# A change to a kernel

A Trainium2 kernel in Tile for eight cores. Each change is traced through the code before it is run; then its result is given, and at the end why.

## The inputs

From the reference program:

~~~python
kernel_name = 'mk_adj_preln_d2_adj_512_28f7ba'
~~~

The reference program's inputs, by name, type and shape, before any split over the cores:

~~~text
x: bfloat16 [128, 128, 512]
adj: bfloat16 [128, 128]
L0_gnn_b: bfloat16 [128]
L1_gnn_Wq: bfloat16 [512, 512]
L1_gnn_bq: bfloat16 [512]
L1_gnn_Wk: bfloat16 [512, 512]
L1_gnn_bk: bfloat16 [512]
L1_gnn_Wv: bfloat16 [512, 512]
L1_gnn_bv: bfloat16 [512]
~~~

## The kernel

This version passes the check below.

~~~python
from concourse import bass, mybir
from concourse.libnrt import get_dma_mask_from_physical, logical_to_physical_core_id
from concourse.masks import make_identity
BF = mybir.dt.bfloat16
F32 = mybir.dt.float32
I32 = mybir.dt.int32
ACT = mybir.ActivationFunctionType
ALU = mybir.AluOpType
AX = mybir.AxisListType
ENG = mybir.EngineType
NCORES = 8
NB = 16
NBATCH = 128
N = 128
D = 512
H = 8
GROUPS = [1, 1, 2, 2, 2, 2, 2, 1, 1, 1, 1]
CHUNKS = (
    [(b, 2, 0, D) for b in range(0, 6, 2)]
    + [(b, 1, 0, D) for b in range(6, 10)]
    + [(b, 1, c, D // 2) for b in range(10, NB) for c in (0, D // 2)]
)
NCH = len(CHUNKS)
TAIL = 13
RUNS = [(b, ch) for b, ch, c0, _ in CHUNKS if c0 == 0]
SAFE_LO, SAFE_HI = 1e-28, 1e28
EPS = 1e-5
def input_shard_spec():
    return {}
def kernel(tc, ins, outs):
    nc = tc.nc
    x, adj = ins["x"], ins["adj"]
    out = outs[0]
    pid = nc.sync.partition_id()
    const_cm = tc.sbuf_pool(name="const", bufs=1)
    const = const_cm.__enter__()
    adj_sb = const.tile([N, N], BF, name="adj_sb")
    wq = const.tile([128, 4, D], BF, name="wq")
    wk = const.tile([128, 4, D], BF, name="wk")
    wv = const.tile([128, 4, D], BF, name="wv")
    rows = const.tile([16, 128], BF, name="rows")
    bvb = const.tile([128, D], BF, name="bvb")
    ident = const.tile([128, 128], BF, name="ident")
    eps = const.tile([128, 1], F32, name="eps")
    adjT = const.tile([128, 128], BF, name="adjT")
    adjT0 = const.tile([128, 128], BF, name="adjT0")
    diag = const.tile([128, 128], BF, name="diag")
    maskT = const.tile([128, 128], BF, name="maskT")
    bias = const.tile([128, 16], F32, name="bias")
    warm = const.tile([128, 512], BF, name="warm")
    recs = const.tile([128, NB, H], F32, name="recs")
    ok = const.tile([128, NB * H], F32, name="ok")
    okc = const.tile([128, 1], F32, name="okc")
    flags = const.tile([128, NCORES], F32, name="flags")
    bq3 = bias[:, 0:4].rearrange("p (m o) -> p m o", o=1)
    bk3 = bias[:, 4:8].rearrange("p (m o) -> p m o", o=1)
    maskT3 = maskT[:].rearrange("p (o i) -> p o i", o=1).broadcast_to([128, 4, 128])
    bvb3 = bvb[:].rearrange("p (h d) -> p h d", h=H)
    with (
        tc.sbuf_pool(name="big", bufs=1) as big,
        tc.sbuf_pool(name="work", bufs=3) as work,
        tc.sbuf_pool(name="grp", bufs=2) as grp,
        tc.psum_pool(name="pmm", bufs=8) as pmm,
    ):
        xall = big.tile([N, NB, D], BF, name="xall")
        recv = [big.tile([N, NCORES - 1, ch, w], BF, name=f"recv{c}") for c, (_, ch, _, w) in enumerate(CHUNKS)]
        def load_x(b, ch):
            nc.sync.dma_start(
                out=xall[:, b : b + ch, :],
                in_=x[bass.ds(pid * ch + b * NCORES, ch), :, :].rearrange("b n d -> n b d"),
            )
        nc.scalar.preload_act_table_set("natural_log_exp_and_others")
        nc.vector.memset(warm[:], 0.0)
        nc.vector.memset(eps[:], EPS)
        nc.vector.memset(rows[:], 0.0)
        nc.vector.memset(flags[:], 1.0)
        def load_x1(b):
            row = x[bass.ds(pid * RUNS[0][1] + b, 1), :, :]
            nc.sync.dma_start(out=xall[:, b, :], in_=row.rearrange("o n d -> (o n) d"))
        wq_in = ins["L1_gnn_Wq"][:, :].rearrange("(k p) n -> p k n", p=128)
        nc.scalar.dma_start(out=wq[:, 0:2, :], in_=wq_in[:, 0:2, :])
        load_x1(0)
        nc.scalar.dma_start(out=adj_sb[:], in_=adj[:, :])
        nc.scalar.dma_start(out=rows[0:4, :], in_=ins["L1_gnn_bq"][:].rearrange("(m p) -> m p", p=128))
        nc.scalar.dma_start(out=rows[4:8, :], in_=ins["L1_gnn_bk"][:].rearrange("(m p) -> m p", p=128))
        nc.scalar.dma_start(out=rows[8:9, :], in_=ins["L0_gnn_b"][:].rearrange("(m p) -> m p", p=128))
        nc.sync.dma_start(out=wq[:, 2:4, :], in_=wq_in[:, 2:4, :])
        load_x1(1)
        nc.sync.dma_start(out=wk[:], in_=ins["L1_gnn_Wk"][:, :].rearrange("(k p) n -> p k n", p=128))
        nc.sync.dma_start(out=wv[:], in_=ins["L1_gnn_Wv"][:, :].rearrange("(k p) n -> p k n", p=128))
        load_x(*RUNS[1])
        nc.sync.dma_start(out=bvb[:], in_=ins["L1_gnn_bv"][:].rearrange("(o n) -> o n", o=1).broadcast_to([128, D]))
        for run in RUNS[2:]:
            load_x(*run)
        make_identity(nc, ident[:])
        xlast = const.tile([128, D], F32, name="xlast")
        vts = []
        for i in range(3):
            vt = const.tile([128, H, 65], BF, name=f"vt{i}")
            nc.gpsimd.memset(vt[:, :, 64:65], 1.0)
            vts.append(vt)
        rmax = const.tile([128, NB], F32, name="rmax")
        rl0 = const.tile([128, NB], F32, name="rl0")
        rstd = const.tile([128, NB], F32, name="rstd")
        nbias = const.tile([128, NB], F32, name="nbias")
        bounds, b0 = [], 0
        for G in GROUPS:
            bounds.append((b0, G))
            b0 += G
        after = [None, None]
        oc_tiles, pms, hs, hTs = {}, {}, {}, {}
        def norm(b0, G):
            st = grp.tile([128, 2, 6], F32, name="st", tag="st")
            mv = grp.tile([128, 2, 2], F32, name="mv", tag="mv")
            sl = slice(b0, b0 + G)
            for i in range(G):
                nc.vector.bn_stats(st[:, i, :], xall[:, b0 + i, :])
                nc.vector.bn_aggr(mv[:, i, :], st[:, i, :])
            lnv = grp.tile([128, 2], F32, name="lnv", tag="lnv")
            nc.scalar.activation(lnv[:, 0:G], mv[:, 0:G, 1], ACT.Ln, bias=eps[:])
            nc.scalar.activation(rstd[:, sl], lnv[:, 0:G], ACT.Exp, scale=-0.5)
            if b0 == 0:
                y = hs[0] = work.tile([128, D], BF, name="h", tag="h", bufs=6)
                nc.vector.tensor_scalar(y[:], xall[:, 0, :], mv[:, 0, 0:1], 0.0, ALU.subtract, ALU.max)
                return nc.vector.tensor_scalar(diag[:], ident[:], rstd[:, 0:1], None, ALU.mult)
            done = nc.vector.scalar_tensor_tensor(nbias[:, sl], mv[:, 0:G, 0], -1.0, rstd[:, sl], ALU.mult, ALU.mult)
            for b in range(b0, b0 + G):
                h = hs[b] = work.tile([128, D], BF, name="h", tag="h", bufs=6)
                nc.scalar.activation(
                    h[:], xall[:, b, :], ACT.Relu, bias=nbias[:, b : b + 1], scale=rstd[:, b : b + 1]
                )
            return done
        def trans_first(hT):
            h = hs[0]
            for half in range(2):
                t = pmm.tile([128, 2, 128], F32, name="t", tag="mm")
                for k in range(2):
                    kk = 2 * half + k
                    nc.tensor.matmul(t[:, k, :], h[:, kk * 128 : (kk + 1) * 128], diag[:], start=True, stop=True)
                if half == 0:
                    after[1] = nc.vector.tensor_copy(hT[:, 0:2, 0, :], t[:])
                else:
                    after[0] = nc.scalar.activation(hT[:, 2:4, 0, :], t[:], ACT.Copy)
        def trans(b, hT, i):
            t = pmm.tile([128, 4, 128], BF, name="t", tag="mm")
            for k in range(4):
                nc.tensor.transpose(t[:, k, :], hs[b][:, k * 128 : (k + 1) * 128], ident[:])
            after[0] = nc.scalar.activation(hT[:, :, i, :], t[:], ACT.Copy)
            local(b, adjT)
        def local(b, adjT):
            h = hs.pop(b)
            a = pmm.tile([128, D], F32, name="a", tag="mm")
            nc.tensor.matmul(a[:], adjT[:], h[:], start=True, stop=True)
            nc.vector.reduce_max(rmax[:, b : b + 1], a[:], AX.X)
            nc.vector.tensor_scalar(rl0[:, b : b + 1], rmax[:, b : b + 1], bias[:, 8:9], 0.0, ALU.add, ALU.max)
        def qk(b0, hT, G, last=False, mid=None):
            qT = grp.tile([128, 4, G, 128], BF, name="qT", tag=f"qT{G}")
            kT = grp.tile([128, 4, G, 128], BF, name="kT", tag=f"kT{G}")
            per = 4 // G
            for mb in range(G):
                for w, dst, b3, bc in ((wq, qT, bq3, 0), (wk, kT, bk3, 4)):
                    ms = list(range(mb * per, mb * per + per))
                    on_dve = dst is qT and G == 1 and not last and (b0 >= TAIL or b0 < 2)
                    parts = [ms]
                    if last:
                        parts = [ms[0:2], ms[2:4]] if dst is qT else [ms[0:2], ms[2:3], ms[3:4]]
                    for part in parts:
                        p = pmm.tile([128, len(part), G, 128], F32, name="p", tag="mm")
                        for mi, m in enumerate(part):
                            for k in range(4):
                                nc.tensor.matmul(
                                    p[:, mi, :, :],
                                    w[:, k, m * 128 : (m + 1) * 128],
                                    hT[:, k, :, :],
                                    start=k == 0,
                                    stop=k == 3,
                                )
                        if mid is not None and mid[0] == (bc, part[-1]):
                            mid[1]()
                        if on_dve:
                            nc.vector.tensor_tensor(
                                dst[:, part[0] : part[-1] + 1].rearrange("p m g n -> p m (g n)"),
                                p[:].rearrange("p m g n -> p m (g n)"),
                                b3[:, part[0] : part[-1] + 1, :].broadcast_to([128, len(part), G * 128]),
                                ALU.add,
                            )
                            continue
                        if dst is kT:
                            nc.scalar.activation(dst[:, part[0] : part[-1] + 1], p[:], ACT.Copy)
                            continue
                        for mi, m in enumerate(part):
                            nc.scalar.activation(dst[:, m], p[:, mi], ACT.Identity, bias=bias[:, m : m + 1])
            return qT, kT
        def vproj(b, i, hT):
            v = vts[b % 3]
            p = pmm.tile([128, H, 64], F32, name="pv", tag="mm")
            for k in range(4):
                nc.tensor.matmul(p[:], hT[:, k, i, :], wv[:, k, :], start=k == 0, stop=k == 3)
            if b == NB - 1:
                nc.scalar.activation(v[:, :, 0:64], p[:], ACT.Copy)
            else:
                after[1] = nc.vector.tensor_tensor(v[:, :, 0:64], p[:], bvb3, ALU.add)
        def scores(b, i, qT, kT):
            pr = work.tile([128, 4, 2, 128], BF, name="pr", tag="pr")
            pm = work.tile([128, 4, 2, 128], BF, name="pm", tag="pm")
            def masked(ms):
                n = 2 * (ms.stop - ms.start)
                nc.vector.tensor_tensor(
                    pm[:, ms].rearrange("p m e i -> p (m e) i"),
                    pr[:, ms].rearrange("p m e i -> p (m e) i"),
                    maskT[:].rearrange("p (o i) -> p o i", o=1).broadcast_to([128, n, 128]),
                    ALU.mult,
                )
            parts = [slice(0, 4)] if b < NB - 1 else [slice(0, 2), slice(2, 4)]
            with tc.high_priority():
                ss = []
                for ms in parts:
                    se = [pmm.tile([128, ms.stop - ms.start, 128], F32, name=f"s{e}", tag="mm") for e in range(2)]
                    ss.append(se)
                    for m in range(ms.start, ms.stop):
                        for e in range(2):
                            r = slice(64 * e, 64 * e + 64)
                            nc.tensor.matmul(
                                se[e][:, m - ms.start, :], kT[r, m, i, :], qT[r, m, i, :], start=True, stop=True
                            )
                for ms, se in zip(parts, ss):
                    for e in range(2):
                        nc.scalar.activation(pr[:, ms, e, :], se[e][:], ACT.Exp, scale=0.125)
                    masked(ms)
            if b == NB - 1:
                xr = xlast
            else:
                xr = work.tile([128, D], F32, name="xr", tag="xr")
                nc.gpsimd.tensor_scalar(xr[:], xall[:, b, :], rl0[:, b : b + 1], None, ALU.add)
            pms[b] = pm, xr
        def weighted(b):
            pm, xr = pms.pop(b)
            v = vts[b % 3]
            r = max(r for r in RUNS if r[0] <= b)
            j = b - r[0]
            if j == 0:
                oc_tiles[r[0]] = work.tile([128, 2, D], BF, name="oc", tag="oc")
            oc = oc_tiles[r[0]]
            mine = [c for c, ch in enumerate(CHUNKS) if ch[0] == r[0]]
            on = work.tile([128, D], F32, name="on", tag="on")
            os = []
            for half in range(2):
                o = pmm.tile([128, 4, 65], F32, name="o", tag="mm")
                os.append(o)
                for hh in range(4):
                    hd = half * 4 + hh
                    nc.tensor.matmul(o[:, hh, :], pm[:, hd // 2, hd % 2, :], v[:, hd, :], start=True, stop=True)
            rcs = [recs[:, b, half * 4 : half * 4 + 4] for half in range(2)]
            for half in range(2):
                nc.vector.reciprocal(rcs[half], os[half][:, :, 64])
            for half in range(2):
                cs = slice(half * 256, half * 256 + 256)
                nc.vector.tensor_tensor(
                    on[:, cs].rearrange("p (h d) -> p h d", h=4),
                    os[half][:, :, 0:64],
                    rcs[half].rearrange("p (h o) -> p h o", o=1).broadcast_to([128, 4, 64]),
                    ALU.mult,
                )
                if b == NB - 1:
                    nc.vector.scalar_tensor_tensor(
                        oc[:, j, cs], on[:, cs], rl0[:, b : b + 1], xr[:, cs], ALU.add, ALU.add
                    )
                elif len(mine) > 1:
                    nc.gpsimd.tensor_tensor(oc[:, j, cs], on[:, cs], xr[:, cs], ALU.add)
            if len(mine) == 1:
                nc.gpsimd.tensor_tensor(oc[:, j, :], on[:], xr[:], ALU.add)
            if j == r[1] - 1:
                exchange(mine, b == NB - 1)
        def send(cc, arm, dst, src, sem):
            rank = arm.logical % NCORES
            ph0 = logical_to_physical_core_id(arm.logical - rank, arm.node_id_4, trn_type="TRN2")
            cc.remote_dma(
                dst,
                src,
                remote_sem=sem,
                pid=ph0 % 8,
                routing_id=arm.pa.rid,
                dma_engine_mask=get_dma_mask_from_physical(arm.pa.phys, ph0),
            )
        def exchange(cs, final):
            b, ch = CHUNKS[cs[0]][0:2]
            oc, r0 = oc_tiles[b], b * NCORES
            nc.sync.dma_start(out=out[r0 : r0 + ch, :, :].rearrange("j n d -> n j d"), in_=oc[:, 0:ch, :])
            if final:
                safety()
            for arm in tc.SwitchCoreId([ENG.Pool, ENG.SP]):
                rank = arm.logical % NCORES
                if rank == 0 and cs[0] == 0:
                    cc.wait_entry_barrier(synchronizes=[])
                for c in cs:
                    _, _, c0, w = CHUNKS[c]
                    cols = slice(c0, c0 + w)
                    if rank == 0:
                        cc.wait_inc(cc.sems[c], recv_total, acquire=[recv[c][:]])
                        nc.sync.dma_start(
                            out=out[r0 + ch : r0 + ch * NCORES, :, cols].rearrange("j n d -> n j d"),
                            in_=recv[c][:].rearrange("p s j d -> p (s j) d"),
                        )
                    else:
                        send(cc, arm, recv[c][:, rank - 1, :, :], oc[:, 0:ch, cols], cc.sems[c])
                if final:
                    if rank == 0:
                        cc.wait_inc(cc.sems[NCH], recv_total, acquire=[flags[:]])
                    else:
                        send(cc, arm, flags[:, rank : rank + 1], okc[:], cc.sems[NCH])
        def safety():
            okc2 = const.tile([128, 2], F32, name="okc2")
            for n, (lo, hi) in enumerate(((0, TAIL), (TAIL, NB))):
                rall = recs[:, lo:hi, :].rearrange("p b h -> p (b h)")
                okn = ok[:, lo * H : hi * H]
                nc.vector.tensor_scalar(okn, rall, 1.0 / SAFE_HI, None, ALU.is_ge)
                nc.vector.scalar_tensor_tensor(okn, rall, 1.0 / SAFE_LO, okn, ALU.is_le, ALU.mult)
                nc.vector.tensor_reduce(okc2[:, n : n + 1], okn, AX.X, ALU.min)
            nc.vector.tensor_tensor(okc[:], okc2[:, 0:1], okc2[:, 1:2], ALU.mult)
        recv_total = 3 * 16 + 4 * 8
        with (
            tc.collective(
                replica_groups=[list(range(NCORES))],
                shared_outs=[r[:] for r in recv] + [flags[:]],
                sems=NCH + 1,
            ) as cc,
            tc.manual_schedule(engines={ENG.PE, ENG.SP}),
        ):
            wp = pmm.tile([128, 512], F32, name="wp", tag="mm")
            for _ in range(13):
                nc.tensor.matmul(wp[:], warm[:, 0:128], warm[:], start=True, stop=True)
            norm(*bounds[0])
            def setup():
                tp = pmm.tile([128, 512], BF, name="tp", tag="mm")
                nc.tensor.transpose(tp[:, 0:128], adj_sb[:], ident[:])
                nc.tensor.transpose(tp[:, 128:144], rows[:], ident[0:16, 0:16])
                with tc.issue_after(normed[1].ins):
                    nc.vector.tensor_copy(bias[:], tp[:, 128:144])
                    nc.vector.tensor_copy(adjT[:], tp[:, 0:128])
                    nc.vector.tensor_scalar(maskT[:], tp[:, 0:128], 0.0, None, ALU.not_equal)
                nc.gpsimd.tensor_scalar(adjT0[:], adjT[:], rstd[:, 0:1], None, ALU.mult)
            normed = [2, None]
            def ahead(g):
                while normed[0] < len(bounds) and bounds[normed[0]][0] < sum(bounds[g]) + 3:
                    with tc.issue_after(after[0].ins):
                        if g == 0:
                            with tc.issue_after(normed[1].ins):
                                norm(*bounds[normed[0]])
                        else:
                            with tc.issue_after(after[1].ins):
                                norm(*bounds[normed[0]])
                    normed[0] += 1
            def new_hT(g):
                G = bounds[g][1]
                hTs[g] = grp.tile([128, 4, G, 128], BF, name="hT", tag=f"hT{G}")
            new_hT(0)
            trans_first(hTs[0])
            with tc.issue_after(after[0].ins), tc.issue_after(after[1].ins):
                normed[1] = norm(*bounds[1])
            for g, (b0, G) in enumerate(bounds):
                hT = hTs.pop(g)
                last = b0 == NB - 1
                mid = ((0, 3), setup) if g == 0 else None
                pend = [b for b in (b0 - 2, b0 - 1) if b in pms]
                if last:
                    mid = (4, 1), lambda: (vproj(b0, 0, hT), weighted(pend.pop()))
                elif G == 2 and len(pend) == 2:
                    mid = (4, 1), lambda: weighted(pend.pop(0))
                qT, kT = qk(b0, hT, G, last, mid)
                if b0 == 8:
                    nc.gpsimd.tensor_tensor(xlast[:], xall[:, NB - 1, :], bvb[:], ALU.add)
                nxt = []
                if g + 1 < len(bounds):
                    new_hT(g + 1)
                    nxt = [(bounds[g + 1][0] + i, hTs[g + 1], i) for i in range(bounds[g + 1][1])]
                if len(pend) == 1 and not last:
                    weighted(pend.pop())
                if g == 0:
                    trans(*nxt.pop())
                    local(0, adjT0)
                if not last:
                    vproj(b0, 0, hT)
                if pend:
                    weighted(pend.pop(0))
                if G == 1:
                    for a in nxt:
                        trans(*a)
                    if pend:
                        weighted(pend.pop(0))
                    scores(b0, 0, qT, kT)
                else:
                    if len(nxt) > 1:
                        trans(*nxt.pop(0))
                    vproj(b0 + 1, 1, hT)
                    for a in nxt:
                        trans(*a)
                    scores(b0, 0, qT, kT)
                    scores(b0 + 1, 1, qT, kT)
                ahead(g)
            weighted(NB - 1)
            fl = const.tile([128, NCORES], F32, name="fl")
            nc.vector.tensor_tensor(fl[:], flags[:], okc[:].broadcast_to([128, NCORES]), ALU.mult)
            fb = const.tile([128, NCORES], BF, name="fb")
            nc.vector.tensor_copy(fb[:], fl[:])
            ones = const.tile([128, 1], BF, name="ones")
            nc.vector.memset(ones[:], 1.0)
            fp = pmm.tile([128, 512], F32, name="fp", tag="mm")
            nc.tensor.matmul(fp[0:1, 0:NCORES], ones[:], fb[:], start=True, stop=True)
            fsum = const.tile([1, 1], F32, name="fsum")
            nc.vector.reduce_sum(fsum[:], fp[0:1, 0:NCORES], AX.X)
            nit = const.tile([1, 1], I32, name="nit")
            nc.vector.tensor_scalar(nit[:], fsum[:], float(128 * NCORES), float(NBATCH), ALU.is_lt, ALU.mult)
    niter = nc.values_load(nit[0:1, 0:1], min_val=0, max_val=NBATCH)
    with (
        tc.sbuf_pool(name="fb", bufs=1) as sb,
        tc.psum_pool(name="fps", bufs=1) as pp,
    ):
        with tc.If(niter != 0), tc.For_i(0, NBATCH, 1) as it:
            xb = sb.tile([128, D], BF, name="xb")
            nc.sync.dma_start(out=xb[:], in_=x[bass.ds(it, 1), :, :].rearrange("o n d -> (o n) d"))
            st = sb.tile([128, 6], F32, name="st")
            mv = sb.tile([128, 2], F32, name="mv")
            nc.vector.bn_stats(st[:], xb[:])
            nc.vector.bn_aggr(mv[:], st[:])
            lnv = sb.tile([128, 1], F32, name="lnv")
            rs = sb.tile([128, 1], F32, name="rs")
            nb = sb.tile([128, 1], F32, name="nb")
            nc.scalar.activation(lnv[:], mv[:, 1:2], ACT.Ln, bias=eps[:])
            nc.scalar.activation(rs[:], lnv[:], ACT.Exp, scale=-0.5)
            nc.vector.scalar_tensor_tensor(nb[:], mv[:, 0:1], -1.0, rs[:], ALU.mult, ALU.mult)
            h = sb.tile([128, D], BF, name="h")
            nc.scalar.activation(h[:], xb[:], ACT.Relu, bias=nb[:], scale=rs[:])
            t = pp.tile([128, 4, 128], BF, name="t")
            for k in range(4):
                nc.tensor.transpose(t[:, k, :], h[:, k * 128 : (k + 1) * 128], ident[:])
            hT = sb.tile([128, 4, 128], BF, name="hT")
            nc.vector.tensor_copy(hT[:], t[:])
            a = pp.tile([128, D], F32, name="a")
            nc.tensor.matmul(a[:], adjT[:], h[:], start=True, stop=True)
            rm = sb.tile([128, 1], F32, name="rm")
            rl = sb.tile([128, 1], F32, name="rl")
            nc.vector.reduce_max(rm[:], a[:], AX.X)
            nc.vector.tensor_scalar(rl[:], rm[:], bias[:, 8:9], 0.0, ALU.add, ALU.max)
            qkT = []
            for nm, w, b3 in (("q", wq, bq3), ("k", wk, bk3)):
                p = pp.tile([128, 4, 128], F32, name="p" + nm)
                for m in range(4):
                    for k in range(4):
                        nc.tensor.matmul(
                            p[:, m, :], w[:, k, m * 128 : (m + 1) * 128], hT[:, k, :], start=k == 0, stop=k == 3
                        )
                d = sb.tile([128, 4, 128], BF, name="T" + nm)
                nc.vector.tensor_tensor(d[:], p[:], b3.broadcast_to([128, 4, 128]), ALU.add)
                qkT.append(d)
            qT, kT = qkT
            p = pp.tile([128, D], F32, name="pvv")
            for k in range(4):
                nc.tensor.matmul(p[:], hT[:, k, :], wv[:, k, :], start=k == 0, stop=k == 3)
            v = sb.tile([128, D], BF, name="v")
            nc.vector.tensor_tensor(v[:], p[:], bvb[:], ALU.add)
            madd = sb.tile([128, 128], F32, name="madd")
            nc.vector.tensor_scalar(madd[:], adj_sb[:], 0.0, -1e9, ALU.is_equal, ALU.mult)
            s = pp.tile([128, 2, 4, 128], F32, name="s")
            for m in range(4):
                for e in range(2):
                    r = slice(64 * e, 64 * e + 64)
                    nc.tensor.matmul(s[:, e, m, :], qT[r, m, :], kT[r, m, :], start=True, stop=True)
            sm = sb.tile([128, 8, 128], F32, name="sm")
            nc.vector.scalar_tensor_tensor(
                sm[:],
                s[:].rearrange("p e m j -> p (e m) j"),
                0.125,
                madd[:].rearrange("p (o j) -> p o j", o=1).broadcast_to([128, 8, 128]),
                ALU.mult,
                ALU.add,
            )
            mx = sb.tile([128, 8], F32, name="mx")
            nc.vector.tensor_reduce(mx[:], sm[:], AX.X, ALU.max)
            nc.vector.tensor_tensor(
                sm[:], sm[:], mx[:].rearrange("p (h o) -> p h o", o=1).broadcast_to([128, 8, 128]), ALU.subtract
            )
            pe = sb.tile([128, 8, 128], BF, name="pe")
            nc.scalar.activation(pe[:], sm[:], ACT.Exp)
            den = sb.tile([128, 8], F32, name="den")
            nc.vector.reduce_sum(den[:], pe[:], AX.X)
            nc.vector.reciprocal(den[:], den[:])
            pt = pp.tile([128, 8, 128], BF, name="pt")
            for hh in range(8):
                nc.tensor.transpose(pt[:, hh, :], pe[:, hh, :], ident[:])
            pT = sb.tile([128, 8, 128], BF, name="pT")
            nc.vector.tensor_copy(pT[:], pt[:])
            o = pp.tile([128, 4, 2, 64], F32, name="o", tag="a")
            for m in range(4):
                for e in range(2):
                    hd = 2 * m + e
                    nc.tensor.matmul(o[:, m, e, :], pT[:, e * 4 + m, :], v[:, hd * 64 : hd * 64 + 64], start=True, stop=True)
            on = sb.tile([128, 4, 2, 64], F32, name="on")
            for e in range(2):
                nc.vector.tensor_tensor(
                    on[:, :, e, :],
                    o[:, :, e, :],
                    den[:, e * 4 : e * 4 + 4].rearrange("p (m o) -> p m o", o=1).broadcast_to([128, 4, 64]),
                    ALU.mult,
                )
            ob = sb.tile([128, D], BF, name="ob")
            nc.vector.scalar_tensor_tensor(
                ob[:], xb[:], rl[:], on[:].rearrange("p m e d -> p (m e d)"), ALU.add, ALU.add
            )
            nc.sync.dma_start(out=out[bass.ds(it, 1), :, :].rearrange("o n d -> (o n) d"), in_=ob[:])
    const_cm.__exit__(None, None, None)
~~~

## The check

Each version is built for the chip and then run in the instruction-level simulator with its race detector on. The run must end, and the outputs must be finite and agree with the reference within bounds. A version can fail by a data race, a semaphore race, a deadlock, NaN or inf, wrong values, a read of memory that it has not written, or a refusal by the build. The simulator fills memory that was never written with NaN and refuses most reads of bytes that still belong to an earlier tile. Tile gives a tile its slot at its first write; tiles of one tag take their slots in the order in which the code first writes them, while other ready work may be reordered; a deadlock over slots is found when the kernel is built.

## Change 1, to the kernel above

~~~diff
--- before.py
+++ after.py
@@ -75,7 +75,7 @@
         nc.vector.memset(rows[:], 0.0)
         nc.vector.memset(flags[:], 1.0)
         def load_x1(b):
-            row = x[bass.ds(pid * RUNS[0][1] + b, 1), :, :]
+            row = x[bass.ds(pid * 2 + b // 2 * 2 * NCORES + b % 2, 1), :, :]
             nc.sync.dma_start(out=xall[:, b, :], in_=row.rearrange("o n d -> (o n) d"))
         wq_in = ins["L1_gnn_Wq"][:, :].rearrange("(k p) n -> p k n", p=128)
         nc.scalar.dma_start(out=wq[:, 0:2, :], in_=wq_in[:, 0:2, :])
@@ -88,7 +88,8 @@
         load_x1(1)
         nc.sync.dma_start(out=wk[:], in_=ins["L1_gnn_Wk"][:, :].rearrange("(k p) n -> p k n", p=128))
         nc.sync.dma_start(out=wv[:], in_=ins["L1_gnn_Wv"][:, :].rearrange("(k p) n -> p k n", p=128))
-        load_x(*RUNS[1])
+        load_x1(2)
+        load_x1(3)
         nc.sync.dma_start(out=bvb[:], in_=ins["L1_gnn_bv"][:].rearrange("(o n) -> o n", o=1).broadcast_to([128, D]))
         for run in RUNS[2:]:
             load_x(*run)
@@ -115,7 +116,7 @@
             sl = slice(b0, b0 + G)
             for i in range(G):
                 nc.vector.bn_stats(st[:, i, :], xall[:, b0 + i, :])
-                nc.vector.bn_aggr(mv[:, i, :], st[:, i, :])
+                done = nc.vector.bn_aggr(mv[:, i, :], st[:, i, :])
             lnv = grp.tile([128, 2], F32, name="lnv", tag="lnv")
             nc.scalar.activation(lnv[:, 0:G], mv[:, 0:G, 1], ACT.Ln, bias=eps[:])
             nc.scalar.activation(rstd[:, sl], lnv[:, 0:G], ACT.Exp, scale=-0.5)
@@ -123,7 +124,7 @@
                 y = hs[0] = work.tile([128, D], BF, name="h", tag="h", bufs=6)
                 nc.vector.tensor_scalar(y[:], xall[:, 0, :], mv[:, 0, 0:1], 0.0, ALU.subtract, ALU.max)
                 return nc.vector.tensor_scalar(diag[:], ident[:], rstd[:, 0:1], None, ALU.mult)
-            done = nc.vector.scalar_tensor_tensor(nbias[:, sl], mv[:, 0:G, 0], -1.0, rstd[:, sl], ALU.mult, ALU.mult)
+            nc.vector.scalar_tensor_tensor(nbias[:, sl], mv[:, 0:G, 0], -1.0, rstd[:, sl], ALU.mult, ALU.mult)
             for b in range(b0, b0 + G):
                 h = hs[b] = work.tile([128, D], BF, name="h", tag="h", bufs=6)
                 nc.scalar.activation(
@@ -146,11 +147,12 @@
             for k in range(4):
                 nc.tensor.transpose(t[:, k, :], hs[b][:, k * 128 : (k + 1) * 128], ident[:])
             after[0] = nc.scalar.activation(hT[:, :, i, :], t[:], ACT.Copy)
-            local(b, adjT)
-        def local(b, adjT):
+            if b > 1:
+                local(b)
+        def local(b):
             h = hs.pop(b)
             a = pmm.tile([128, D], F32, name="a", tag="mm")
-            nc.tensor.matmul(a[:], adjT[:], h[:], start=True, stop=True)
+            nc.tensor.matmul(a[:], adjT[:] if b else adjT0[:], h[:], start=True, stop=True)
             nc.vector.reduce_max(rmax[:, b : b + 1], a[:], AX.X)
             nc.vector.tensor_scalar(rl0[:, b : b + 1], rmax[:, b : b + 1], bias[:, 8:9], 0.0, ALU.add, ALU.max)
         def qk(b0, hT, G, last=False, mid=None):
@@ -336,19 +338,15 @@
                 nc.tensor.transpose(tp[:, 128:144], rows[:], ident[0:16, 0:16])
                 with tc.issue_after(normed[1].ins):
                     nc.vector.tensor_copy(bias[:], tp[:, 128:144])
-                    nc.vector.tensor_copy(adjT[:], tp[:, 0:128])
+                    after[1] = nc.vector.tensor_copy(adjT[:], tp[:, 0:128])
                     nc.vector.tensor_scalar(maskT[:], tp[:, 0:128], 0.0, None, ALU.not_equal)
                 nc.gpsimd.tensor_scalar(adjT0[:], adjT[:], rstd[:, 0:1], None, ALU.mult)
             normed = [2, None]
             def ahead(g):
                 while normed[0] < len(bounds) and bounds[normed[0]][0] < sum(bounds[g]) + 3:
                     with tc.issue_after(after[0].ins):
-                        if g == 0:
-                            with tc.issue_after(normed[1].ins):
-                                norm(*bounds[normed[0]])
-                        else:
-                            with tc.issue_after(after[1].ins):
-                                norm(*bounds[normed[0]])
+                        with tc.issue_after(after[1].ins):
+                            normed[1] = norm(*bounds[normed[0]])
                     normed[0] += 1
             def new_hT(g):
                 G = bounds[g][1]
@@ -368,21 +366,27 @@
                     mid = (4, 1), lambda: weighted(pend.pop(0))
                 qT, kT = qk(b0, hT, G, last, mid)
                 if b0 == 8:
-                    nc.gpsimd.tensor_tensor(xlast[:], xall[:, NB - 1, :], bvb[:], ALU.add)
+                    with tc.issue_after(after[0].ins):
+                        nc.gpsimd.tensor_tensor(xlast[:], xall[:, NB - 1, :], bvb[:], ALU.add)
                 nxt = []
                 if g + 1 < len(bounds):
                     new_hT(g + 1)
                     nxt = [(bounds[g + 1][0] + i, hTs[g + 1], i) for i in range(bounds[g + 1][1])]
                 if len(pend) == 1 and not last:
                     weighted(pend.pop())
-                if g == 0:
-                    trans(*nxt.pop())
-                    local(0, adjT0)
                 if not last:
                     vproj(b0, 0, hT)
                 if pend:
                     weighted(pend.pop(0))
-                if G == 1:
+                if g == 0:
+                    trans(*nxt.pop())
+                    scores(b0, 0, qT, kT)
+                    after[1] = normed[1]
+                    ahead(g)
+                    with tc.issue_after(normed[1].ins):
+                        local(0)
+                        local(1)
+                elif G == 1:
                     for a in nxt:
                         trans(*a)
                     if pend:
@@ -396,7 +400,8 @@
                         trans(*a)
                     scores(b0, 0, qT, kT)
                     scores(b0 + 1, 1, qT, kT)
-                ahead(g)
+                if g:
+                    ahead(g)
             weighted(NB - 1)
             fl = const.tile([128, NCORES], F32, name="fl")
             nc.vector.tensor_tensor(fl[:], flags[:], okc[:].broadcast_to([128, NCORES]), ALU.mult)
~~~

### Trace

1. The diff, hunk by hunk.
 - `load_x1`: the DRAM row index becomes `pid * 2 + b // 2 * 2 * NCORES + b % 2`; the destination is still `xall[:, b, :]`.
 - `load_x(*RUNS[1])` becomes `load_x1(2)` and `load_x1(3)`, two DMAs on the SP queue.
 - `norm`: `done` is now the last `bn_aggr`; the `nbias` instruction stays but is not returned.
 - `trans` and `local`: `trans` calls `local(b)` only for `b > 1`; `local` picks `adjT0` for batch 0 and `adjT` otherwise. Tag `mm`, plus `rmax` and `rl0`.
 - `setup` and `ahead`: `after[1]` is set to the `adjT` copy; `ahead` always nests both `after` edges and stores the new `normed[1]`.
 - `xlast`: the Pool add is wrapped in `issue_after(after[0].ins)`.
 - Main loop at `g == 0`: the order becomes `vproj`, `trans(1)`, `scores(0)`, `ahead(0)`, `local(0)`, `local(1)`.
 - `ahead(g)` at the loop's end runs only for `g > 0`.

2. Row indices. With b = 0 and 1 the index is `pid*2` and `pid*2 + 1`, equal to the old `pid * RUNS[0][1] + b` with a run of 2. With b = 2 and 3 it is `pid*2 + 16` and `pid*2 + 17`. The old `load_x(2, 2)` used `pid * 2 + 2 * 8`, two rows, the same rows. For pid 7 the last row is 31, below 128. Each DMA moves a [128, 512] block into one `xall` column, so shapes match. `RUNS[2:]` still starts at b = 4. All 16 columns are loaded once.

3. `done` in `norm`. For batch 0 the early `return` hands back the `diag` instruction, as before. For the others `done` is assigned inside `for i in range(G)`, with G of 1 or 2, so it is always bound. It serves only as a scheduling anchor on VectorE; the data edge from `rstd` and `nbias` to the `Relu` activations comes from the tiles. No data hangs on the returned object.

4. Are all `after` and `normed` entries set before use? At g = 0, `trans_first` sets both `after` entries, and `normed[1] = norm(*bounds[1])` runs before the loop. `setup` is called from `qk` as `mid` at (0, 3), when q's single part [0..3] has been multiplied; it reads `normed[1].ins`, which is norm of batch 1. Then `vproj(0)` overwrites `after[1]`, `trans(1)` sets `after[0]`, and `after[1] = normed[1]` precedes `ahead(0)`. Nothing is None there.

5. How far does `ahead(0)` go? The bounds begin (0,1), (1,1), (2,2), (4,2). The test is `bounds[2][0] = 2 < 0 + 1 + 3`, true, so batches 2 and 3 are normalised; `4 < 4` is false. Live `h` tiles are then 0, 1, 2 and 3, since `hs.pop(0)` and `hs.pop(1)` come after. That is 4 of `bufs=6`. At g = 1 the bound is 1 + 1 + 3 = 5, so norm(4, 2) follows, making two more after 0 and 1 were read by `local`. No slot cycle appears there.

6. PSUM tag `mm` at g = 0 in writing order: `wp`, `t`, `t`, `p`, `tp`, `p`, `pv`, `t`, `s0`, `s1`, `a`, `a`. With 8 slots `s0`, `s1` and the two `a` tiles need four slots back; the four oldest tiles are `wp`, the two `t` tiles and the first `p`. All of those are read by instructions that come earlier in the code: `trans_first` copies and the q bias add. `wp` has no reader at all, and its last matmul is an earlier PE instruction. The `issue_after(normed[1].ins)` around `local` puts the reductions behind norm of batch 2, which needs only `xall` and `eps` and its VectorE anchors. No backward edge forms.

7. `adjT0` for batch 0. `setup` writes `adjT`, then Pool writes `adjT0` from `adjT` and `rstd[:, 0:1]`; `local(0)` reads it later. `h` of batch 0 is the unscaled relu of x minus mean, so scaling the stationary rows by `rstd` is still the matching choice. Batch 1 takes `adjT`. Both reads follow their writes.

8. The moved block: who reads what `local(0)` writes? `local` writes `rl0[:, b : b + 1]`, and it is the only writer of `rl0` in the code. Its readers include `scores`: `nc.gpsimd.tensor_scalar(xr[:], xall[:, b, :], rl0[:, b : b + 1], None, ALU.add)` for every batch but the last. Before the change, `local(0, adjT0)` stood ahead of `scores(b0, 0, qT, kT)`. Now the order at g = 0 is `scores(b0, 0, qT, kT)`, then `ahead(g)`, then `local(0)`.

 Question: can some edge make the Pool add wait for the later write? Tile derives its dependencies from the order in which the instructions are traced. A read traced before the write gives at most a write-after-read edge, which makes the write wait for the read. Scheduling freedom cannot turn it round.

 Question: is column 0 of `rl0` filled by anything earlier? `rl0 = const.tile([128, NB], F32, name="rl0")` has no memset. `trans(1)` runs before `scores(0)` but skips `local` because `b > 1` is false, so not even another column has been written. The read at batch 0 is the first access to the whole tile, and a tile receives its slot only at its first write. No hunk touches the body of `scores`, so the printed add stands.

9. The consequence. The Pool add takes its per-partition scalar from bytes the kernel has not written. If the run goes past that, the scalar is NaN, `xr` is NaN throughout, and `weighted(0)` adds it into `oc[:, 0, :]`, which is stored and sent to the other cores. The unwritten read comes before any NaN output.

10. Remaining batches. `scores(1)` at g = 1 reads `rl0[:, 1:2]`, written by `local(1)` at the end of g = 0. For b ≥ 2, `trans` calls `local(b)` in the iteration before that batch's scores. Only batch 0 is affected.

11. The `xlast` hunk. `after[0]` holds a ScalarE instruction and the block traces a Pool one; `issue_after` adds edges only on the anchor's engine, so no new order arises. Its operands `xall` column 15 and `bvb` are loaded long before in the code.

12. Weighing. The row indices, anchors, `h` slots and PSUM slots hold. The one fault is certain on every schedule: `rl0` column 0 is read by the Pool add in `scores(0)` before `local(0)` has written it. The forecast is a read of never-written memory, met before the NaN it would spread could be judged in an output.

Verdict before the run: it reads memory that it has not written, or goes out of bounds (chance of passing: 3 in 100).

### Result

The version read memory that it had not written, or went out of bounds.

~~~text
concourse.bass_interp.WorkerFailure: Worker process crashed during simulation: 1 (exit code 1), 2 (exit code 1), 3 (exit code 1), 4 (exit code 1), 5 (exit code 1), 6 (exit code 1), 7 (exit code 1), 8 (exit code 1)
Worker 1 raised RuntimeError: Attempt to read data for sbuf tensor rl0_190 (id: 49) accessed memory that's uninitialized
(The other workers' errors are in this exception's `raised`, and on stderr.)
~~~

## Trying a fix

Step 8 found this fault: the message's `rl0_190` is the tile whose column 0 the Pool add of `scores(0)` reads before `local(0)` writes it. The repair moves only that add behind `local(0)`, ahead of `weighted(0)`, so the postponed reductions stay postponed.

~~~diff
--- before.py
+++ after.py
@@ -234,5 +234,6 @@
             else:
                 xr = work.tile([128, D], F32, name="xr", tag="xr")
-                nc.gpsimd.tensor_scalar(xr[:], xall[:, b, :], rl0[:, b : b + 1], None, ALU.add)
+                if b:
+                    nc.gpsimd.tensor_scalar(xr[:], xall[:, b, :], rl0[:, b : b + 1], None, ALU.add)
             pms[b] = pm, xr
         def weighted(b):
@@ -387,4 +388,5 @@
                         local(0)
                         local(1)
+                    nc.gpsimd.tensor_scalar(pms[0][1][:], xall[:, 0, :], rl0[:, 0:1], None, ALU.add)
                 elif G == 1:
                     for a in nxt:
~~~

The add for batch 0 now follows the write of `rl0[:, 0:1]`, and `weighted(0)` at g = 1 reads `xr` after it. Tag `xr` still gets its first writes in batch order, with three slots and no new tile. The remaining risk is a slot cycle from the moved add, or a race that the early stop hid; the anchors run only from norm of batches 2 and 3 to the reductions, so none is expected. Chance of passing: 90 in 100.

The patched version passed the check.

The pass confirms the order: `rl0[:, 0:1]` is now written before the Pool add of batch 0 reads it, and `weighted(0)` follows. The patch cures the fault and keeps the postponed `local` calls; it was not run on a chip. The forecast's "the anchors run only from norm of batches 2 and 3 to the reductions" is false: `ahead` also anchors `norm` behind both `after` entries. The other hunks were not tested one by one.

## Why change 1 failed

Dependencies follow the order in which the code is traced, so a write traced later can only wait for an earlier read; it cannot feed it. The rule comes from how Tile tracks accesses. In the earlier kernel `local(0, adjT0)` stood before `scores`, which protected the same line.

On a chip (not run) the add would take leftover SBUF bytes as its scalar, so batch 0's output would carry them: real harm, not a checker's objection.

The trace in hindsight. The forecast before the run was right, and step 8 decided it. Step 6 has one false statement: norm "needs only `xall` and `eps` and its VectorE anchors". The anchor for `local` is batch 3's `bn_aggr`, which takes no `eps`; its `st` and `mv` are the third tiles of two-slot tags, so they also wait for readers of norm(0)'s tiles. The ScalarE instructions of that norm are also anchored behind `after[0]`. No cycle follows from that, and the patched version, with the same anchors, builds and ends. That pass also bears out steps 2, 4 and 5 in the simulator. Step 9 is false where it says that the result is "sent to the other cores": in `exchange` every core but rank 0 sends its rows to rank 0 alone, and rank 0 sends nothing. The forecast does not rest on it.

To carry over. When a call is moved past another in traced code, list every tile region the moved call writes and check that no reader that needs those values, here the residual add inside `scores`, is now traced before it.
